# Causal cross-attention and expert-choice mixture-of-experts layer with a shared expert

A Trainium2 kernel in Tile, and a series of changes to it. Each change is traced through the code, then its result is given.

The attention phase projects keys, values and queries with matmuls split into high and low `float32r` parts, runs a causal softmax over 32 batches, and spills keys, values and outputs to DRAM tiles. The feed-forward phase walks token groups of up to three 128-row tiles. `job` runs eight steps of gate/up matmul, `mid` calls, the previous step's `down`, then `post` calls, so the next group's projection, layer norm, transposes and gate logits are interleaved with the running job. `Route` softmaxes the logits and picks 12 tokens per expert and batch; each expert gathers its rows from `K.xn` and scatter-adds weighted results into `K.out`. The last group is prepared early, parked in `K.xT`, and passed through the shared expert after all routed experts. Dependencies tracked by the framework order reads and writes, while `tc.manual_schedule` keeps PE, ScalarE, DVE and SP in printed order during this phase.

## The inputs

The reference program's inputs, by name, type and shape:

~~~text
x: float32 [32, 100, 512]
ctx_1024: float32 [32, 722, 512]
L0_xattn_WQ: float32 [512, 512]
L0_xattn_WK: float32 [512, 512]
L0_xattn_WV: float32 [512, 512]
L0_xattn_Wfc: float32 [512, 512]
L0_xattn_bfc: float32 [512]
L0_ffn_gate_w: float32 [16, 512]
L0_ffn_Wg: float32 [16, 1024, 512]
L0_ffn_Wu: float32 [16, 1024, 512]
L0_ffn_Wd: float32 [16, 512, 1024]
L0_ffn_Ws_g: float32 [1024, 512]
L0_ffn_Ws_u: float32 [1024, 512]
L0_ffn_Ws_d: float32 [512, 1024]
~~~

## The kernel

This version passes the check below.

~~~python
from contextlib import ExitStack, nullcontext
import concourse.bass as bass
import concourse.tile as tile
from concourse import mybir
from concourse._compat import with_exitstack
F32 = mybir.dt.float32
FR = mybir.dt.float32r
U32 = mybir.dt.uint32
AF = mybir.ActivationFunctionType
ALU = mybir.AluOpType
AX = mybir.AxisListType
PSUM = bass.MemoryType.PSUM
B, S, D, H, DK = 32, 100, 512, 16, 32
T = B * S
NE, CAP, FF = 16, 12, 1024
NC4 = D // 128
NFC = FF // 128
NSB = 8
SB = T // NSB
TCKW = dict(schedule_with_timeline_sim=True)
FB = dict(x1=6, xn=2, g=2, h=2)
KVB = [2, 2, 3, 3, 3, 3, 3, 3, 3]
KSTART = [sum(KVB[:j]) for j in range(len(KVB))]
KMAX = 384
KS = 1
FC_AT = 9
BUF = dict(cr=4, raw=6, cx=8, x=5, v=2, kk=2, kt=3, vt=2, q=3, p=5, pt=5, y=2, pj=2, sc=1, tr=2)
GROUPS = [3, 2, 3, 3, 3, 3, 3, 3, 2]
GMAX = 384
NSLOT = B * CAP
NST = NSLOT // 128
EPS = 1e-5
NEG = -3.0e38
ISCALE = 1.0 / (DK ** 0.5)
def f32(ap):
    return ap.bitcast(F32)
class Env:
    pass
def mm3(nc, out, terms, first=True, last=True, by_term=False):
    seq = [(t, p) for p in ((0, 0), (0, 1), (1, 0)) for t in terms]
    if by_term:
        seq = [(t, p) for t in terms for p in ((0, 0), (0, 1), (1, 0))]
    n = len(seq)
    for i, (t, (a, b)) in enumerate(seq):
        r = nc.tensor.matmul(out, t[0][a], t[1][b],
                             start=(first and i == 0), stop=(last and i == n - 1))
    return r.ins
def attention(tc, K, F):
    nc = tc.nc
    with ExitStack() as ctx, ExitStack() as kvctx:
        def pool(name, bufs, stack=ctx, **kw):
            return stack.enter_context(tc.tile_pool(name=name, bufs=bufs, **kw))
        wqp = pool("a_wq", 1)
        xn1 = pool("a_xn1", 1)
        ktp = pool("a_kt", BUF["kt"])
        qp = pool("a_q", BUF["q"])
        cst = pool("a_c", 1)
        stp = pool("a_st", 3)
        vp = pool("a_v", BUF["v"])
        pp = pool("a_p", BUF["p"])
        ptp = pool("a_pt", BUF["pt"])
        yp = pool("a_y", BUF["y"])
        wvp = pool("a_wv", 1, kvctx, side="right")
        vtp = pool("a_vt", BUF["vt"], kvctx, side="right")
        raw = pool("a_raw", BUF["raw"], kvctx, side="right")
        wkp = pool("a_wk", 1, kvctx, side="right")
        kkp = pool("a_kk", BUF["kk"], kvctx, side="right")
        crp = pool("a_cr", BUF["cr"], kvctx, side="right")
        cxp = pool("a_cx", BUF["cx"], kvctx, side="right")
        xp = pool("a_x", BUF["x"], kvctx, side="right")
        xnp = [pool("a_xn0", 1, kvctx, side="right"), xn1]
        scctx = ctx.enter_context(ExitStack())
        ps_kv = pool("a_kv", BUF["pj"], space=PSUM)
        ps_sc = pool("a_sc", BUF["sc"], scctx, space=PSUM, side="right")
        ps_ms = pool("a_ms", BUF["tr"], space=PSUM)
        mask = cst.tile([S, S], F32, name="mask")
        WH, WL = [], []
        for w, wpool in enumerate((wkp, wvp, wqp)):
            WH.append(wpool.tile([128, NC4, D], FR, name=f"wh{w}"))
            WL.append(wpool.tile([128, NC4, D], FR, name=f"wl{w}"))
        nsb = K.nsb
        def split(hi, lo, src, eng=None):
            nc.scalar.copy(hi, src)
            (eng or nc.vector).tensor_tensor(lo, src, f32(hi), ALU.subtract)
        def load_w(w, dk):
            r = raw.tile([128, D], F32, name="raw")
            nc.sync.dma_start(r, K.wA[w, :, dk, :])
            return r
        def split_w(w, dk, r):
            split(WH[w][:, dk, :], WL[w][:, dk, :], r)
        def load_wc(w, c):
            r = raw.tile([128, D], F32, name="raw")
            nc.sync.dma_start(r.rearrange("p (d n) -> p d n", d=NC4),
                              K.wA[w, :, :, c * 128:(c + 1) * 128])
            return r
        def split_wc(w, c, r, eng=None):
            cs = slice(c * 128, (c + 1) * 128)
            split(WH[w][:, :, cs], WL[w][:, :, cs], r.rearrange("p (d n) -> p d n", d=NC4), eng)
        cur = {}
        def ctx_load(j, d):
            t0, n = KSTART[j] * 128, KVB[j] * 128
            cr = crp.tile([128, KMAX], F32, name="cr")
            nc.sync.dma_start(cr[:, 0:n], K.ctxT[d, :, t0:t0 + n])
            cur["cr", j, d] = cr
        def ctx_split(j, d, eng=nc.gpsimd):
            n = KVB[j] * 128
            cr = cur.pop(("cr", j, d))
            h = cxp.tile([128, KMAX], FR, name="cxh")
            l = cxp.tile([128, KMAX], FR, name="cxl")
            nc.scalar.copy(h[:, 0:n], cr[:, 0:n])
            eng.tensor_tensor(l[:, 0:n], cr[:, 0:n], f32(h[:, 0:n]), ALU.subtract)
            cur.setdefault(("ch", j), []).append(h)
            cur.setdefault(("cl", j), []).append(l)
        def x_load(sb, b):
            if b == 0:
                cur["xh", sb] = xnp[sb % 2].tile([128, NC4, SB], FR, name="xnh")
                cur["xl", sb] = xnp[sb % 2].tile([128, NC4, SB], FR, name="xnl")
            xt = xp.tile([S, D], F32, name="xt")
            r0 = (sb * 4 + b) * S
            nc.sync.dma_start(xt, K.x[r0:r0 + S, :])
            cur["x", sb, b] = xt
        def x_stats(sb, b):
            st = stp.tile([S, 6], F32, name="bst")
            mv = stp.tile([S, 2], F32, name="mv")
            rs = stp.tile([S, 1], F32, name="rs")
            nc.vector.bn_stats(st, cur["x", sb, b])
            nc.vector.bn_aggr(mv, st)
            nc.gpsimd.tensor_scalar(rs, mv[:, 1:2], EPS, None, ALU.add)
            nc.gpsimd.tensor_tensor(rs, rs, K.nhalf[0:S, 0:1], ALU.pow)
            cur["mv", sb, b] = mv, rs
        def x_norm(sb, b):
            xt = cur["x", sb, b]
            mv, rs = cur["mv", sb, b]
            nc.vector.tensor_scalar(xt, xt, mv[:, 0:1], rs, ALU.subtract, ALU.mult)
        def x_turn(sb, b):
            xt = cur["x", sb, b]
            tp = ps_ms.tile([128, NC4, 128], F32, name="ms")
            for dk in range(NC4):
                nc.tensor.transpose(tp[:, dk, 0:S], xt[:, dk * 128:(dk + 1) * 128],
                                    K.ident[0:S, 0:S])
            cs = slice(b * S, (b + 1) * S)
            split(cur["xh", sb][:, :, cs], cur["xl", sb][:, :, cs], tp[:, :, 0:S])
        def vproj(j, i):
            ps = ps_kv.tile([128, D], F32, name="kv")
            cs = slice(i * 128, (i + 1) * 128)
            ch, cl = cur["ch", j], cur["cl", j]
            mm3(nc, ps, [((ch[d][:, cs], cl[d][:, cs]),
                          (WH[1][:, d, :], WL[1][:, d, :])) for d in range(NC4)],
                by_term=(j == 0))
            return ps
        def vkeep(j, i, ps):
            v = vtp.tile([128, D], F32, name="vt")
            nc.scalar.copy(v, ps)
            t0 = (KSTART[j] + i) * 128
            nc.sync.dma_start(K.vD[t0:t0 + 128, :], v)
        def kproj(j, c):
            n = KVB[j] * 128
            cs = slice(c * 128, (c + 1) * 128)
            ch, cl = cur["ch", j], cur["cl", j]
            pk = ps_kv.tile([128, D], F32, name="kv")
            mm3(nc, pk[:, 0:n], [((WH[0][:, d, cs], WL[0][:, d, cs]),
                                  (ch[d][:, 0:n], cl[d][:, 0:n])) for d in range(NC4)],
                by_term=(j == 0))
            return pk
        def kkeep(j, c, pk):
            t0, n = KSTART[j] * 128, KVB[j] * 128
            kk = kkp.tile([128, KMAX], F32, name="kk")
            nc.scalar.copy(kk[:, 0:n], pk[:, 0:n])
            nc.sync.dma_start(K.kD[:, c, t0:t0 + n], kk[:, 0:n])
        def kload(u):
            sb, c = divmod(u, NC4)
            kt = ktp.tile([128, SB], F32, name="kt")
            nc.sync.dma_start(kt, K.kD[:, c, sb * SB:(sb + 1) * SB])
            cur["k", u] = kt
        def vload(sb):
            v = vp.tile([S, 4, D], F32, name="v")
            nc.sync.dma_start(v, K.vD[sb * SB:(sb + 1) * SB, :].rearrange("(b s) d -> s b d", b=4))
            for b in range(4):
                cur["v", sb, b] = v[:, b, :]
        def qproj(u):
            sb, c = divmod(u, NC4)
            cs = slice(c * 128, (c + 1) * 128)
            nh, nl = cur["xh", sb], cur["xl", sb]
            pq = ps_kv.tile([128, D], F32, name="kv")
            mm3(nc, pq[:, 0:SB], [((WH[2][:, d, cs], WL[2][:, d, cs]),
                                   (nh[:, d, :], nl[:, d, :])) for d in range(NC4)])
            return pq
        def qkeep(u, pq):
            q = qp.tile([128, SB], F32, name="q")
            nc.scalar.copy(q, pq[:, 0:SB])
            cur["q", u] = q
        def scores(u):
            q, kt = cur["q", u], cur["k", u]
            sc = ps_sc.tile([S, 4, D], F32, name="sc")
            for b in range(4):
                cs = slice(b * S, (b + 1) * S)
                for h in range(4):
                    rows = slice(32 * h, 32 * h + 32)
                    nc.tensor.matmul(sc[:, h, cs], q[rows, cs], kt[rows, cs], start=True, stop=True)
            cur["sc", u] = sc
        def sm_max(u, hb):
            sc = cur["sc", u]
            p = pp.tile([S, 2, 4, S], F32, name="p")
            mx = stp.tile([S, 8], F32, name="mx")
            for bb in range(2):
                b = hb * 2 + bb
                cs = slice(b * S, (b + 1) * S)
                for h in range(4):
                    nc.vector.tensor_tensor_reduce(
                        out=p[:, bb, h, :], in0=sc[:, h, cs], in1=mask, scale=ISCALE,
                        scalar=NEG, op0=ALU.add, op1=ALU.max,
                        accum_out=mx[:, bb * 4 + h:bb * 4 + h + 1])
            pv = p.rearrange("p b h k -> p (b h) k")
            cur["p", u, hb] = p, pv, mx
        def sm_sub(u, hb):
            p, pv, mx = cur["p", u, hb]
            nc.gpsimd.tensor_tensor(pv, pv, mx[:, :, None].to_broadcast([S, 8, S]), ALU.subtract)
        def sm_exp(u, hb):
            pv = cur["p", u, hb][1]
            nc.scalar.activation(pv, pv, AF.Exp)
        def sm_sum(u, hb):
            p, pv, mx = cur["p", u, hb]
            sm = stp.tile([S, 8], F32, name="sm")
            nc.vector.tensor_reduce(sm, pv, AX.X, ALU.add)
            nc.vector.reciprocal(sm, sm)
            cur["sm", u, hb] = sm
        def sm_mul(u, hb):
            pv, sm = cur["p", u, hb][1], cur["sm", u, hb]
            nc.gpsimd.tensor_tensor(pv, pv, sm[:, :, None].to_broadcast([S, 8, S]), ALU.mult)
        def p_turn(u, b):
            p = cur["p", u, b // 2][0]
            tp = ps_ms.tile([128, NC4, 128], F32, name="ms")
            for h in range(4):
                nc.tensor.transpose(tp[0:S, h, 0:S], p[:, b % 2, h, :], K.ident[0:S, 0:S])
            cur["tp", u, b] = tp
        def p_keep(u, b):
            pt = ptp.tile([S, 4, S], F32, name="pt")
            nc.scalar.copy(pt, cur["tp", u, b][0:S, :, 0:S])
            cur["pt", u, b] = pt
        def values(u):
            sb, c = divmod(u, NC4)
            ys = ps_ms.tile([128, NC4, 128], F32, name="ms")
            for b in range(4):
                pt, v = cur["pt", u, b], cur["v", sb, b]
                for h in range(4):
                    d0 = c * 128 + 32 * h
                    nc.tensor.matmul(ys[32 * h:32 * h + 32, b, 0:S], v[:, d0:d0 + 32],
                                     pt[:, h, :], start=True, stop=True)
            cur["y", u] = ys
        def y_keep(u):
            sb, c = divmod(u, NC4)
            y = yp.tile([128, SB], F32, name="y")
            nc.scalar.copy(y.rearrange("p (b s) -> p b s", b=4), cur["y", u][:, :, 0:S])
            q = nc.scalar if u == nsb * NC4 - 1 else nc.sync
            q.dma_start(K.yD[c, :, sb * SB:(sb + 1) * SB], y)
        NU = nsb * NC4
        blocks = range(2, len(KVB))
        def prologue():
            nc.gpsimd.dma_start(mask, K.mask)
            wk = [load_wc(0, 0)]
            for d in range(NC4):
                ctx_load(0, d)
            wk += [load_wc(0, c) for c in range(1, NC4)]
            wv = [load_w(1, 0), load_w(1, 1)]
            split_wc(0, 0, wk[0])
            for d in range(NC4):
                ctx_split(0, d, nc.vector)
            wv.append(load_w(1, 2))
            for b in range(2):
                x_load(0, b)
            p0 = kproj(0, 0)
            split_wc(0, 1, wk[1])
            wv.append(load_w(1, 3))
            kkeep(0, 0, p0)
            p0 = kproj(0, 1)
            split_wc(0, 2, wk[2])
            split_wc(0, 3, wk[3])
            for b in range(2, 4):
                x_load(0, b)
            for d in range(NC4):
                ctx_load(1, d)
            wq = [load_wc(2, 0), load_wc(2, 1)]
            kkeep(0, 1, p0)
            p0 = kproj(0, 2)
            split_w(1, 0, wv[0])
            split_w(1, 1, wv[1])
            kkeep(0, 2, p0)
            p0 = kproj(0, 3)
            split_w(1, 2, wv[2])
            x_stats(0, 0)
            split_w(1, 3, wv[3])
            wq += [load_wc(2, 2), load_wc(2, 3)]
            kkeep(0, 3, p0)
            p0 = vproj(0, 0)
            x_norm(0, 0)
            x_stats(0, 1)
            x_stats(0, 2)
            x_norm(0, 1)
            x_stats(0, 3)
            for d in range(NC4):
                ctx_split(1, d, nc.vector)
            x_norm(0, 2)
            x_norm(0, 3)
            vkeep(0, 0, p0)
            p0 = vproj(0, 1)
            split_wc(2, 0, wq[0])
            for d in range(NC4):
                ctx_load(2, d)
            x_load(1, 0)
            vkeep(0, 1, p0)
            for c in range(NC4):
                kkeep(1, c, kproj(1, c))
                if c == 0:
                    for b in range(4):
                        x_turn(0, b)
                if c:
                    split_wc(2, c, wq[c], nc.gpsimd)
                    ctx_split(2, c - 1)
                else:
                    kload(0)
            ctx_load(3, 0)
            vkeep(1, 0, vproj(1, 0))
        with tc.manual_schedule():
            prologue()
            for u in range(NU):
                sb, c = divmod(u, NC4)
                mine, a, back = u < NU, u - 1, u - 2
                a = a if a >= 0 else None
                back = back if back >= 0 else None
                j, ck = divmod(u - KS, NC4)
                j += 2
                kv = mine and j in blocks
                vv = kv and ck < KVB[j]
                jn, d = divmod(u + NC4 - KS, NC4)
                jn += 2
                jl, dl = divmod(u + NC4 + 2 - KS, NC4)
                jl += 2
                xs = mine and sb + 1 < nsb
                end = u - (NU - 3)
                if mine:
                    if u > 0:
                        kload(u)
                    if jl in blocks and (jl, dl) != (3, 0):
                        ctx_load(jl, dl)
                    sn, bn = divmod(u + 5, NC4)
                    if sn < nsb:
                        x_load(sn, bn)
                if FC_AT <= u < FC_AT + NC4:
                    fr = load_w(3, u - FC_AT)
                if u == FC_AT + NC4:
                    F.load_consts()
                if end == 0:
                    F.chunk_load()
                    F.chunk_load()
                if end == 1:
                    pr.add(0)
                    pr.stats(0)
                    pr.rsqrt(0)
                if end == 2:
                    pr.add(2)
                    pr.stats(2)
                    pr.rsqrt(1)
                    pr.store(0)
                if a is not None:
                    scores(a)
                if u - 3 >= 0:
                    y_keep(u - 3)
                if a is not None:
                    sm_max(a, 0)
                    sm_sub(a, 0)
                    sm_max(a, 1)
                    sm_sub(a, 1)
                if end == 0:
                    pr.bias(0)
                if end == 1:
                    pr.bias(1)
                if end == 2:
                    pr.rsqrt(2)
                if mine:
                    qkeep(u, qproj(u))
                if a is not None:
                    sm_exp(a, 0)
                if end == 0:
                    pr.split_y(0)
                if back is not None:
                    p_turn(back, 0)
                    p_turn(back, 1)
                    p_keep(back, 0)
                    p_keep(back, 1)
                if xs:
                    x_stats(sb + 1, c)
                if end == 0:
                    pr.split_y(1)
                if end == 2:
                    pr.norm(1)
                if a is not None:
                    sm_exp(a, 1)
                    sm_sum(a, 0)
                    sm_mul(a, 0)
                if kv:
                    kkeep(j, ck, kproj(j, ck))
                if end == 1:
                    pr.fc(1)
                    pr.norm(0)
                    F.chunk_split(0, 0)
                if end == 2:
                    pr.turn(0)
                    pr.norm(2)
                if mine and c == 1:
                    vload(sb)
                if back is not None:
                    p_turn(back, 2)
                    p_turn(back, 3)
                    p_keep(back, 2)
                    p_keep(back, 3)
                if xs:
                    x_norm(sb + 1, c)
                if a is not None:
                    sm_sum(a, 1)
                    sm_mul(a, 1)
                if end == 0:
                    pr.split_y(2)
                if end == 1:
                    pr.bias(2, nc.vector)
                    pr.add(1)
                    pr.stats(1)
                if mine and jn in blocks:
                    ctx_split(jn, d)
                if FC_AT <= u < FC_AT + NC4:
                    F.fc_split(u - FC_AT, fr)
                if u == 0:
                    vkeep(1, 1, vproj(1, 1))
                if vv:
                    vkeep(j, ck, vproj(j, ck))
                if xs:
                    x_turn(sb + 1, c)
                if end == 0:
                    pr.fc(0)
                if end == 1:
                    pr.fc(2)
                if end == 2:
                    F.chunk_split(0, 1)
                    pr.turn(1)
                if back is not None:
                    values(back)
                if end == -1:
                    kvctx.close()
                    F.open_first()
                    pr = F.prep(0, lambda: ps_kv.tile([128, D], F32, name="kv"),
                                lambda: ps_ms.tile([128, NC4, 128], F32, name="ms"))
                    pr.load_y()
                    for i in range(pr.nt):
                        pr.load_x(i)
            last = NU - 1
            pr.store(1)
            scores(last)
            y_keep(last - 2)
            for hb in range(2):
                sm_max(last, hb)
                sm_sub(last, hb)
            for b in range(4):
                p_turn(last - 1, b)
                p_keep(last - 1, b)
            pr.turn(2)
            values(last - 1)
            for hb in range(2):
                sm_exp(last, hb)
                sm_sum(last, hb)
                sm_mul(last, hb)
                if hb == 0:
                    y_keep(last - 1)
                    pr.logits()
                    F.chunk_split(0, 2)
            pr.store(2)
            F.chunk_split(1)
            scctx.close()
            F.open_gu()
            F.begin(pr.done())
            pr.tokens()
            for b in range(4):
                p_turn(last, b)
                p_keep(last, b)
            F.begun()
            values(last)
            y_keep(last)
class FeedForward:
    def __init__(self, tc, K, top):
        self.tc, self.K, self.nc = tc, K, tc.nc
        self.starts = [sum(GROUPS[:g]) for g in range(len(GROUPS))]
        self.sw, self.raws, self.asked, self.nxt = {}, {}, 0, 0
        self.pend = self.late = None
        self.scat = {}
        def pool(name, bufs):
            return top.enter_context(tc.tile_pool(name=name, bufs=bufs, side="right"))
        wfp = pool("f_wf", 1)
        self.wfh = wfp.tile([128, NC4, D], FR, name="wfh")
        self.wfl = wfp.tile([128, NC4, D], FR, name="wfl")
        self.bfc = wfp.tile([128, D], F32, name="bfc")
        self.base = wfp.tile([128, 4], F32, name="base")
        self.gr = wfp.tile([128, NC4, NE], F32, name="gr")
        self.gw = wfp.tile([128, NC4, 64], FR, name="gw")
        self.LG = wfp.tile([128, T // 128, NE], F32, name="LG")
        self.stacks = [top.enter_context(ExitStack()) for _ in range(3)]
    def load_consts(self):
        nc, K, gw, gr = self.nc, self.K, self.gw, self.gr
        nc.sync.dma_start(self.bfc, K.bfc)
        nc.sync.dma_start(self.base, K.base)
        nc.sync.dma_start(gr, K.gwT)
        nc.gpsimd.memset(f32(gw), 0.0)
        nc.scalar.copy(gw[:, :, 0:NE], gr)
        nc.vector.tensor_tensor(gw[:, :, 32:32 + NE], gr, f32(gw[:, :, 0:NE]), ALU.subtract)
    def fc_split(self, d, r):
        nc = self.nc
        nc.scalar.copy(self.wfh[:, d, :], r)
        nc.vector.tensor_tensor(self.wfl[:, d, :], r, f32(self.wfh[:, d, :]), ALU.subtract)
    def pool(self, k, name, bufs, **kw):
        return self.stacks[k].enter_context(
            self.tc.tile_pool(name=name, bufs=bufs, reuse_waits="tile", **kw))
    def open_first(self):
        def pool(name, bufs):
            return self.pool(0, name, bufs, side="right")
        self.stp = pool("f_st", 4)
        self.bigp = pool("f_big", 2)
        self.yp = pool("f_y", 1)
        self.rawp = pool("f_raw", 2)
        self.x1p = pool("f_x1", FB["x1"])
        self.xnp = pool("f_xn", FB["xn"])
        self.wp = [pool("f_w0", 1), pool("f_w1", 1)]
        self.xtp = [pool("f_xt0", 1)]
        self.gp = pool("f_g", FB["g"])
        self.hp = pool("f_h", FB["h"])
    def open_gu(self):
        self.ps_gu = self.pool(1, "f_gu", 3, space=PSUM, side="right")
    def open_rest(self):
        def pool(name, bufs, **kw):
            return self.pool(2, name, bufs, **kw)
        self.wp += [pool(f"f_w{f}", 1) for f in range(2, NFC)]
        self.xtp.append(pool("f_xt1", 1))
        self.cst = pool("f_c", 1)
        self.ps_m = pool("f_m", 2, space=PSUM)
        self.ps_dn = pool("f_dn", 3, space=PSUM)
    def xt_tiles(self):
        p = self.xtp[self.nxt % 2]
        self.nxt += 1
        return (p.tile([128, NC4, GMAX], FR, name="xh"), p.tile([128, NC4, GMAX], FR, name="xl"))
    def chunk_load(self):
        n = self.asked
        if n < NFC * (self.K.ne + 2):
            self.raws[n] = self.rawp.tile([128, 3 * D], F32, name="wraw")
            e = n // NFC % (self.K.ne + 1)
            self.nc.sync.dma_start(self.raws[n], self.K.wE[e, n % NFC])
            self.asked += 1
    def chunk_split(self, n, part=None):
        nc, f = self.nc, n % NFC
        if n not in self.sw:
            hl = self.wp[f].tile([128, 2, 3 * D], FR, name=f"whl{f}")
            self.sw[n] = hl[:, 0, :], hl[:, 1, :]
        h, l = self.sw[n]
        r = self.raws[n]
        cs = slice(0, 3 * D) if part is None else slice(part * D, (part + 1) * D)
        nc.scalar.copy(h[:, cs], r[:, cs])
        nc.vector.tensor_tensor(l[:, cs], r[:, cs], f32(h[:, cs]), ALU.subtract)
        if part in (None, 2):
            self.chunk_load()
    def prep(self, g, pm=None, pt=None):
        if pm is None:
            pm = lambda: self.ps_m.tile([128, D], F32, name="m")
            pt = lambda: pm().rearrange("p (c t) -> p c t", c=NC4)
        return Prep(self, g, pm, pt)
    def gate_up(self, n, xh, xl, nt):
        return self.hidden(nt, *self.gate_up_mm(n, xh, xl, nt))
    def gate_up_mm(self, n, xh, xl, nt):
        nc, t = self.nc, nt * 128
        wh, wl = self.sw[n]
        pg = self.ps_gu.tile([128, D], F32, name="gu")
        pu = self.ps_gu.tile([128, D], F32, name="gu")
        for o, p in ((0, pg), (D, pu)):
            mm3(nc, p[:, 0:t], [((wh[:, o + d * 128:o + d * 128 + 128],
                                  wl[:, o + d * 128:o + d * 128 + 128]),
                                 (xh[:, d, 0:t], xl[:, d, 0:t])) for d in range(NC4)])
        return pg, pu, wh, wl
    def hidden(self, nt, pg, pu, wh, wl):
        nc, t = self.nc, nt * 128
        g = self.gp.tile([128, GMAX], F32, name="g")
        nc.scalar.activation(g[:, 0:t], pg[:, 0:t], AF.Gelu)
        nc.vector.tensor_tensor(g[:, 0:t], g[:, 0:t], pu[:, 0:t], ALU.mult)
        hh = self.hp.tile([128, GMAX], FR, name="hh")
        hl = self.hp.tile([128, GMAX], FR, name="hl")
        nc.scalar.copy(hh[:, 0:t], g[:, 0:t])
        nc.vector.tensor_tensor(hl[:, 0:t], g[:, 0:t], f32(hh[:, 0:t]), ALU.subtract)
        return hh, hl, wh, wl
    def down(self):
        if not self.pend:
            return
        acc, f, nt, sink, (hh, hl, wh, wl) = self.pend
        self.pend = None
        for i in range(nt):
            cs = slice(i * 128, (i + 1) * 128)
            if f == 0:
                acc.append(self.ps_dn.tile([128, D], F32, name="dn"))
            mm3(self.nc, acc[i], [((hh[:, cs], hl[:, cs]), (wh[:, 2 * D:], wl[:, 2 * D:]))],
                first=(f == 0), last=(f == NFC - 1))
            if f == NFC - 1:
                sink(i, acc[i])
    def begin(self, ready):
        self.ready = {0: ready}
        xh, xl, x1s = ready
        self.started = self.gate_up_mm(0, xh, xl, GROUPS[0])
    def begun(self):
        self.started = self.hidden(GROUPS[0], *self.started)
    def job(self, e, xh, xl, nt, sink, mid, post):
        acc = []
        for f in range(NFC):
            if self.started:
                parts, self.started = self.started, None
            else:
                parts = self.gate_up(e * NFC + f, xh, xl, nt)
            for p in mid.get(f, []):
                p()
            self.down()
            self.pend = acc, f, nt, sink, parts
            for p in post.get(f, []):
                p()
    def run(self):
        self.open_rest()
        ng = len(GROUPS) - 1
        def at(d, f, *calls):
            d.setdefault(f, []).extend(calls)
        for g in range(ng):
            mid, post = {}, {}
            if g == 0:
                for f in range(NFC - 2):
                    at(post, f, lambda f=f: self.chunk_split(f + 2))
            if g + 1 < ng:
                p = self.prep(g + 1)
                z = 0
                if g + 2 == ng:
                    z = 2
                    q = Late(self, ng)
                    at(post, 0, q.split_y)
                    at(mid, 1, lambda: q.fc(0))
                    at(mid, 2, lambda: q.fc(1))
                    for i in range(q.nt):
                        at(post, 1 + i, lambda q=q, i=i: q.ln(i))
                        at(post, 2 + i, lambda q=q, i=i: q.store(i))
                        at(mid, 3 + i, lambda q=q, i=i: q.turn(i))
                    at(mid, 5, q.logits)
                    at(post, 5, q.tokens)
                at(post, z, p.load_y, *[lambda i=i: p.load_x(i) for i in range(p.nt)])
                at(post, z + 1, *[lambda i=i: p.bias(i) for i in range(p.nt)])
                at(post, z + 1, p.split_y)
                for i in range(p.nt):
                    f = z + 2 + i
                    at(mid, f, lambda p=p, i=i: p.fc(i))
                    at(post, f, lambda p=p, i=i: p.ln(i))
                    at(post, min(f + 1, 7), lambda p=p, i=i: p.store(i))
                    at(mid, min(f + 2, 7), lambda p=p, i=i: p.turn(i))
                if z == 0:
                    at(mid, 7, p.logits)
                    at(post, 7, p.tokens)
            if g + 3 == ng:
                q = Late(self, ng)
                at(post, 6, q.load_y)
                at(post, 7, q.bias)
            if g == ng - 1:
                r = self.route = Route(self)
                at(mid, 0, p.logits)
                at(post, 0, p.tokens, lambda: Route.softmax(self))
                at(mid, 1, lambda: r.turn(0, 12))
                at(mid, 2, lambda: r.turn(12, 12), lambda: r.turn(24, 1))
                at(post, 2, r.load)
                at(post, 3, *[lambda j=j: r.top(j) for j in range(4)], r.exchange)
                at(mid, 5, r.slots)
                at(post, 5, lambda: self.gather(0, r))
                for i in range(NST):
                    at(mid, 7, lambda i=i: self.gturn(0, i))
                for f in range(1, NFC):
                    at(post, f, lambda f=f: self.chunk_split(NFC + f - 1))
            xh, xl, x1s = self.ready.pop(g)
            self.job(0, xh, xl, GROUPS[g], self.shared_sink(self.starts[g], x1s), mid, post)
            if g + 1 < ng:
                self.ready[g + 1] = p.done()
        for e in range(self.K.ne):
            mid, post = {}, {}
            if e + 1 < self.K.ne:
                at(post, 0, lambda: self.gather(e + 1, r))
                for i in range(NST):
                    at(mid, 3 + i, lambda i=i: self.gturn(e + 1, i))
            else:
                at(post, 0, self.late.load)
            at(post, 0, lambda: self.chunk_split(NFC * (e + 2) - 1))
            for f in range(1, NFC):
                at(post, f, lambda f=f: self.chunk_split(NFC * (e + 2) + f - 1))
            xh, xl = self.xg
            self.job(e + 1, xh, xl, NST, self.expert_sink(e), mid, post)
        q, ne = self.late, self.K.ne
        xh, xl = self.xg
        self.job(ne + 1, xh, xl, q.nt, q.sink, {},
                 {0: [lambda: self.chunk_split(NFC * (ne + 2) - 1)], 5: [q.load_out]})
        self.down()
    def shared_sink(self, t0, x1s):
        def sink(i, ps):
            self.nc.vector.tensor_tensor(x1s[i], ps, x1s[i], ALU.add)
            self.nc.sync.dma_start(self.K.out[(t0 + i) * 128:(t0 + i + 1) * 128, :], x1s[i])
        return sink
    def gather(self, e, r):
        nc = self.nc
        self.gx = self.bigp.tile([128, NST, D], F32, name="big")
        for j in range(NST):
            i = e * NST + j
            nc.gpsimd.indirect_dma_start(
                out=self.gx[:, j, :], out_offset=None, in_=self.K.xn,
                in_offset=bass.IndirectOffsetOnAxis(ap=r.isl[:, i:i + 1], axis=0))
    def gturn(self, e, j):
        nc = self.nc
        if j == 0:
            self.xg = self.xt_tiles()
        xh, xl = self.xg
        tp = self.ps_m.tile([128, D], F32, name="m")
        for d in range(NC4):
            nc.tensor.transpose(tp[:, d * 128:(d + 1) * 128],
                                self.gx[:, j, d * 128:(d + 1) * 128], self.K.ident)
        tv = tp.rearrange("p (c t) -> p c t", c=NC4)
        cs = slice(j * 128, (j + 1) * 128)
        nc.scalar.copy(xh[:, :, cs], tv)
        nc.vector.tensor_tensor(xl[:, :, cs], tv, f32(xh[:, :, cs]), ALU.subtract)
    def expert_sink(self, e):
        nc, tc, scat, r = self.nc, self.tc, self.scat, self.route
        def sink(j, ps):
            i = e * NST + j
            o = self.x1p.tile([128, D], F32, name="x1")
            nc.scalar.activation(o, ps, AF.Copy, scale=r.wsl[:, i:i + 1])
            ins = nc.gpsimd.indirect_dma_start(
                out=self.K.out, out_offset=bass.IndirectOffsetOnAxis(ap=r.isl[:, i:i + 1], axis=0),
                in_=o, in_offset=None, compute_op=ALU.add).ins
            for x in scat.get(e, []):
                tc.declare_no_dep(ins, x, reason="one expert's slots are different tokens")
            for x in scat.get(e - 1, []):
                tc.add_manual_dep(ins, x.name, mybir.DependencyInfo(
                    mybir.DependencyClass.Sync, mybir.DependencyReason.DATA))
            scat.setdefault(e, []).append(ins)
        return sink
class Prep:
    def __init__(self, F, g, pm, pt):
        self.F, self.pm, self.pt = F, pm, pt
        self.t0, self.nt = F.starts[g], GROUPS[g]
        self.xb, self.ps, self.mv, self.xn = {}, {}, {}, {}
        self.xh = None
    def load_y(self):
        F, n, t0 = self.F, self.nt * 128, self.t0
        self.yr = F.bigp.tile([128, NC4, GMAX], F32, name="big")
        F.nc.sync.dma_start(self.yr[:, :, 0:n],
                            F.K.yD[:, :, t0 * 128:t0 * 128 + n].rearrange("c p t -> p c t"))
    def split_y(self, i=None):
        nc, yr, n = self.F.nc, self.yr, self.nt * 128
        if not i:
            self.yh = self.F.yp.tile([128, NC4, GMAX], FR, name="yh")
            self.yl = self.F.yp.tile([128, NC4, GMAX], FR, name="yl")
        cs = slice(0, n) if i is None else slice(i * 128, (i + 1) * 128)
        nc.scalar.copy(self.yh[:, :, cs], yr[:, :, cs])
        nc.vector.tensor_tensor(self.yl[:, :, cs], yr[:, :, cs], f32(self.yh[:, :, cs]), ALU.subtract)
    def rows(self, i):
        return slice((self.t0 + i) * 128, (self.t0 + i + 1) * 128)
    def load_x(self, i):
        self.xb[i] = self.F.x1p.tile([128, D], F32, name="x1")
        self.F.nc.sync.dma_start(self.xb[i], self.F.K.x[self.rows(i), :])
    def bias(self, i, eng=None):
        (eng or self.F.nc.gpsimd).tensor_tensor(self.xb[i], self.xb[i], self.F.bfc, ALU.add)
    def fc(self, i):
        F, cs = self.F, slice(i * 128, (i + 1) * 128)
        self.ps[i] = self.pm()
        mm3(F.nc, self.ps[i], [((self.yh[:, d, cs], self.yl[:, d, cs]),
                                (F.wfh[:, d, :], F.wfl[:, d, :])) for d in range(NC4)])
    def add(self, i):
        self.F.nc.vector.tensor_tensor(self.xb[i], self.ps.pop(i), self.xb[i], ALU.add)
    def stats(self, i):
        F, nc = self.F, self.F.nc
        st = F.stp.tile([128, 6], F32, name="bst")
        mv = F.stp.tile([128, 2], F32, name="mv")
        nc.vector.bn_stats(st, self.xb[i])
        nc.vector.bn_aggr(mv, st)
        self.mv[i] = mv
    def rsqrt(self, i):
        F, nc = self.F, self.F.nc
        rs = F.stp.tile([128, 1], F32, name="rs")
        nc.gpsimd.tensor_scalar(rs, self.mv[i][:, 1:2], EPS, None, ALU.add)
        nc.gpsimd.tensor_tensor(rs, rs, F.K.nhalf[:, 0:1], ALU.pow)
        self.mv[i] = self.mv[i], rs
    def norm(self, i):
        F, nc = self.F, self.F.nc
        mv, rs = self.mv[i]
        xn = F.xnp.tile([128, D], F32, name="xn")
        nc.vector.tensor_scalar(xn, self.xb[i], mv[:, 0:1], rs, ALU.subtract, ALU.mult)
        self.xn[i] = xn
    def ln(self, i):
        self.add(i)
        self.stats(i)
        self.rsqrt(i)
        self.norm(i)
    def store(self, i):
        self.F.nc.sync.dma_start(self.F.K.xn[self.rows(i), :], self.xn[i])
    def turn(self, i):
        F, nc, cs = self.F, self.F.nc, slice(i * 128, (i + 1) * 128)
        if self.xh is None:
            self.xh, self.xl = F.xt_tiles()
        tv = self.pt()
        for d in range(NC4):
            nc.tensor.transpose(tv[:, d, :], self.xn[i][:, d * 128:(d + 1) * 128], F.K.ident)
        nc.scalar.copy(self.xh[:, :, cs], tv)
        nc.vector.tensor_tensor(self.xl[:, :, cs], tv, f32(self.xh[:, :, cs]), ALU.subtract)
    def logits(self):
        F, nc, n = self.F, self.F.nc, self.nt * 128
        lg = self.pm()
        for t, xx in enumerate((self.xh, self.xl)):
            for d in range(NC4):
                nc.tensor.matmul(lg[0:64, 0:n], F.gw[:, d, :], xx[:, d, 0:n],
                                 start=(t == 0 and d == 0), stop=(t == 1 and d == NC4 - 1))
        lt = F.yp.tile([NE, D], F32, name="so")
        nc.scalar.copy(lt[:, 0:n], lg[32:32 + NE, 0:n])
        nc.vector.tensor_tensor(lt[:, 0:n], lt[:, 0:n], lg[0:NE, 0:n], ALU.add)
        self.lt = lt
    def tokens(self):
        F, nc, nt, t0 = self.F, self.F.nc, self.nt, self.t0
        tk = self.pm()
        for i in range(nt):
            nc.tensor.transpose(tk[:, i * NE:(i + 1) * NE], self.lt[:, i * 128:(i + 1) * 128],
                                F.K.ident[0:NE, 0:NE])
        nc.vector.tensor_copy(F.LG[:, t0:t0 + nt, :],
                              tk[:, 0:nt * NE].rearrange("p (i e) -> p i e", e=NE))
    def done(self):
        return self.xh, self.xl, [self.xb[i] for i in range(self.nt)]
class Late(Prep):
    def __init__(self, F, g):
        if F.late is None:
            F.late = self
            m = lambda: F.ps_m.tile([128, D], F32, name="m")
            super().__init__(F, g, m, lambda: m().rearrange("p (c t) -> p c t", c=NC4))
        else:
            self.__dict__ = F.late.__dict__
    def load_y(self):
        F = self.F
        super().load_y()
        x = F.bigp.tile([128, NC4, GMAX], F32, name="big").rearrange("p c t -> p (c t)")
        for i in range(self.nt):
            self.xb[i] = x[:, i * D:(i + 1) * D]
            F.nc.sync.dma_start(self.xb[i], F.K.x[self.rows(i), :])
    def bias(self):
        for i in range(self.nt):
            super().bias(i)
    def store(self, i):
        super().store(i)
        self.F.nc.sync.dma_start(self.F.K.out[self.rows(i), :], self.xb[i])
    def tokens(self):
        super().tokens()
        n = self.nt * 128
        for k, t in enumerate((self.xh, self.xl)):
            self.F.nc.sync.dma_start(self.F.K.xT[k], f32(t[:, :, 0:n]))
    def load(self):
        F, n = self.F, self.nt * 128
        F.xg = F.xt_tiles()
        for k, t in enumerate(F.xg):
            F.nc.sync.dma_start(f32(t[:, :, 0:n]), F.K.xT[k])
    def load_out(self):
        F = self.F
        self.o = []
        for i in range(self.nt):
            o = F.x1p.tile([128, D], F32, name="x1")
            F.nc.sync.dma_start(o, F.K.out[self.rows(i), :])
            self.o.append(o)
    def sink(self, i, ps):
        F = self.F
        F.nc.vector.tensor_tensor(self.o[i], ps, self.o[i], ALU.add)
        F.nc.sync.dma_start(F.K.out[self.rows(i), :], self.o[i])
class Route:
    def __init__(self, F):
        self.F, self.nc = F, F.nc
    @staticmethod
    def softmax(F):
        nc, LG, NT = F.nc, F.LG, T // 128
        sm = F.cst.tile([128, 2, NT], F32, name="rsm")
        nc.vector.tensor_reduce(sm[:, 0], LG, AX.X, ALU.max)
        nc.vector.tensor_tensor(LG, LG, sm[:, 0, :, None].to_broadcast([128, NT, NE]), ALU.subtract)
        nc.scalar.activation(LG, LG, AF.Exp)
        nc.vector.tensor_reduce(sm[:, 1], LG, AX.X, ALU.add)
        nc.vector.reciprocal(sm[:, 1], sm[:, 1])
        nc.vector.tensor_tensor(LG, LG, sm[:, 1, :, None].to_broadcast([128, NT, NE]), ALU.mult)
    def turn(self, b0, nb):
        F, nc = self.F, self.nc
        so = F.bigp.tile([128, NC4, GMAX], F32, name="big").rearrange("p c t -> p (c t)")
        for t0 in range(0, nb, 4):
            nt = min(4, nb - t0)
            tb = F.ps_m.tile([128, D], F32, name="m")
            for i in range(nt):
                nc.tensor.transpose(tb[0:NE, i * 128:(i + 1) * 128], F.LG[:, b0 + t0 + i, :],
                                    F.K.ident)
            nc.vector.tensor_copy(so[0:NE, t0 * 128:(t0 + nt) * 128], tb[0:NE, 0:nt * 128])
        nc.sync.dma_start(F.K.sD[:, b0 * 128:(b0 + nb) * 128], so[0:NE, 0:nb * 128])
    def load(self):
        F, nc = self.F, self.nc
        sc = F.bigp.tile([128, NC4, GMAX], F32, name="big")
        self.sv, self.s2 = sc[:, :, 0:S], sc[:, :, S:2 * S]
        nc.sync.dma_start(self.sv, F.K.sD.rearrange("e (b t) -> (e b) t", t=S)
                          .rearrange("(p j) t -> p j t", j=4))
        self.v8 = F.cst.tile([128, 4, 16], F32, name="v8")
        self.i8 = F.cst.tile([128, 4, 16], U32, name="i8")
    def top(self, j):
        nc, v8, i8, sv, s2 = self.nc, self.v8, self.i8, self.sv, self.s2
        nc.vector.max(v8[:, j, 0:8], sv[:, j, :])
        nc.vector.max_index(i8[:, j, 0:8], v8[:, j, 0:8], sv[:, j, :])
        nc.vector.match_replace(s2[:, j, :], v8[:, j, 0:8], sv[:, j, :], -1.0)
        nc.vector.max(v8[:, j, 8:16], s2[:, j, :])
        nc.vector.max_index(i8[:, j, 8:16], v8[:, j, 8:16], s2[:, j, :])
    def exchange(self):
        F, nc = self.F, self.nc
        pk = F.cst.tile([128, 2, 4, CAP], F32, name="pk")
        nc.vector.tensor_copy(pk[:, 0], self.v8[:, :, 0:CAP])
        nc.vector.tensor_copy(pk[:, 1], self.i8[:, :, 0:CAP])
        nc.vector.tensor_tensor(pk[:, 1], pk[:, 1],
                                F.base[:, :, None].to_broadcast([128, 4, CAP]), ALU.add)
        nc.sync.dma_start(F.K.rD.rearrange("t (p s) -> p t s", p=128),
                          pk.rearrange("p t j c -> p t (j c)"))
        self.rr = F.cst.tile([NE * NST, 2, 128], F32, name="rr")
        nc.sync.dma_start(self.rr, F.K.rD.rearrange("t (i l) -> i t l", l=128))
    def slots(self):
        F, nc, n = self.F, self.nc, NE * NST
        ps = F.ps_m.tile([128, D], F32, name="m")
        for t in range(2):
            nc.tensor.transpose(ps[:, t * n:(t + 1) * n], self.rr[:, t, :], F.K.ident[0:n, 0:n])
        self.wsl = F.cst.tile([128, n], F32, name="wsl")
        self.isl = F.cst.tile([128, n], U32, name="isl")
        nc.vector.tensor_copy(self.wsl, ps[:, 0:n])
        nc.vector.tensor_copy(self.isl, ps[:, n:2 * n])
@with_exitstack
def tile_kernel(ctx, tc, x, ctxT, wA, wE, bfc, gwT, ident, mask, base, out):
    nc = tc.nc
    K = Env()
    K.nsb, K.ne = NSB, NE
    K.x, K.ctxT, K.wA, K.wE, K.bfc, K.gwT, K.mask, K.base, K.out = \
        x, ctxT, wA, wE, bfc, gwT, mask, base, out
    dram = ctx.enter_context(tc.tile_pool(name="dram", bufs=1, space=bass.MemoryType.DRAM))
    K.kD = dram.tile([128, NC4, T], F32, name="kD")
    K.vD = dram.tile([T, D], F32, name="vD")
    K.yD = dram.tile([NC4, 128, T], F32, name="yD")
    K.xn = dram.tile([T, D], F32, name="xnD")
    K.xT = dram.tile([2, 128, NC4, GROUPS[-1] * 128], F32, name="xTD")
    K.sD = dram.tile([NE, T], F32, name="sD")
    K.rD = dram.tile([2, NE * NSLOT], F32, name="rD")
    top = ctx.enter_context(tc.tile_pool(name="top", bufs=1))
    K.ident = top.tile([128, 128], F32, name="ident")
    K.nhalf = top.tile([128, 4], F32, name="nhalf")
    nc.scalar.dma_start(K.ident, ident)
    nc.vector.memset(K.nhalf, -0.5)
    F = FeedForward(tc, K, ctx)
    attention(tc, K, F)
    E = mybir.EngineType
    with tc.manual_schedule(engines={E.PE, E.Activation, E.DVE, E.SP}):
        F.run()
def kernel(**inputs):
    import numpy as np
    import concourse.bacc as bacc
    from concourse.bass_utils import run_bass_kernel_spmd
    g = {k: np.asarray(v) for k, v in inputs.items()}
    a, m = "L0_xattn_", "L0_ffn_"
    def kxm(w):
        return w.T.reshape(NC4, 128, -1).transpose(1, 0, 2)
    def chunks(wg, wu, wd):
        parts = []
        for w in (wg, wu):
            t = w.reshape(NFC, 128, NC4, 128).transpose(0, 3, 2, 1)
            parts.append(t.reshape(NFC, 128, D))
        parts.append(wd.T.reshape(NFC, 128, D))
        return np.concatenate(parts, axis=2)
    wE = [chunks(g[m + "Ws_g"], g[m + "Ws_u"], g[m + "Ws_d"])]
    for e in range(NE):
        wE.append(chunks(g[m + "Wg"][e], g[m + "Wu"][e], g[m + "Wd"][e]))
    ctx = g["ctx_1024"][:, :S]
    rows = np.arange(128)[:, None] * 4 + np.arange(4)[None, :]
    arrays = {
        "x": g["x"].reshape(T, D),
        "ctxT": ctx.reshape(T, NC4, 128).transpose(1, 2, 0),
        "wA": np.stack([kxm(g[a + n]) for n in ("WK", "WV", "WQ", "Wfc")]),
        "wE": np.stack(wE),
        "bfc": np.broadcast_to(g[a + "bfc"], (128, D)),
        "gwT": kxm(g[m + "gate_w"]),
        "ident": np.eye(128, dtype=np.float32),
        "mask": np.where(np.tril(np.ones((S, S), bool)), 0.0, -1e30).astype(np.float32),
        "base": ((rows % B) * S).astype(np.float32),
    }
    arrays = {k: np.ascontiguousarray(v) for k, v in arrays.items()}
    nc = bacc.Bacc("TRN2", target_bir_lowering=False, num_devices=1)
    args = [nc.dram_tensor(k, list(v.shape), F32, kind="ExternalInput").ap() for k, v in arrays.items()]
    args.append(nc.dram_tensor("out_0_dram", [T, D], F32, kind="ExternalOutput").ap())
    with tile.TileContext(nc, **TCKW) as tc:
        tile_kernel(tc, *args)
    r = run_bass_kernel_spmd(nc, [arrays], core_ids=[0])
    return r.results[0]["out_0_dram"].reshape(B, S, D)
~~~

## The check

Each version is built for the chip and then run in the instruction-level simulator with its race detector on. The run must end, and the outputs must be finite and agree with the reference within bounds. A version can fail by a data race (a PSUM bank conflict among them), a semaphore race, a deadlock, NaN or inf, wrong values, a read of memory that it has not written, or a refusal by the build. The simulator fills memory that was never written with NaN and refuses most reads of bytes that still belong to an earlier tile. Tile gives a tile its slot at its first write; tiles of one tag take their slots in the order in which the code first writes them, while other ready work may be reordered; a deadlock over slots is found when the kernel is built.

## Change 1, to the kernel above

~~~diff
--- before.py
+++ after.py
@@ -623,80 +623,58 @@
                 p()
     def run(self):
         self.open_rest()
-        ng = len(GROUPS) - 1
-        def at(d, f, *calls):
-            d.setdefault(f, []).extend(calls)
-        for g in range(ng):
+        ng = len(GROUPS)
+        for g, nt in enumerate(GROUPS):
             mid, post = {}, {}
+            def at(d, f, *calls):
+                d.setdefault(f, []).extend(calls)
             if g == 0:
                 for f in range(NFC - 2):
                     at(post, f, lambda f=f: self.chunk_split(f + 2))
             if g + 1 < ng:
                 p = self.prep(g + 1)
-                z = 0
-                if g + 2 == ng:
-                    z = 2
-                    q = Late(self, ng)
-                    at(post, 0, q.split_y)
-                    at(mid, 1, lambda: q.fc(0))
-                    at(mid, 2, lambda: q.fc(1))
-                    for i in range(q.nt):
-                        at(post, 1 + i, lambda q=q, i=i: q.ln(i))
-                        at(post, 2 + i, lambda q=q, i=i: q.store(i))
-                        at(mid, 3 + i, lambda q=q, i=i: q.turn(i))
-                    at(mid, 5, q.logits)
-                    at(post, 5, q.tokens)
-                at(post, z, p.load_y, *[lambda i=i: p.load_x(i) for i in range(p.nt)])
-                at(post, z + 1, *[lambda i=i: p.bias(i) for i in range(p.nt)])
-                at(post, z + 1, p.split_y)
+                at(post, 0, p.load_y, *[lambda i=i: p.load_x(i) for i in range(p.nt)])
+                at(post, 1, *[lambda i=i: p.bias(i) for i in range(p.nt)])
+                at(post, 1, p.split_y)
                 for i in range(p.nt):
-                    f = z + 2 + i
-                    at(mid, f, lambda p=p, i=i: p.fc(i))
-                    at(post, f, lambda p=p, i=i: p.ln(i))
-                    at(post, min(f + 1, 7), lambda p=p, i=i: p.store(i))
-                    at(mid, min(f + 2, 7), lambda p=p, i=i: p.turn(i))
-                if z == 0:
-                    at(mid, 7, p.logits)
-                    at(post, 7, p.tokens)
-            if g + 3 == ng:
-                q = Late(self, ng)
-                at(post, 6, q.load_y)
-                at(post, 7, q.bias)
+                    at(mid, 2 + i, lambda p=p, i=i: p.fc(i))
+                    at(post, 2 + i, lambda p=p, i=i: p.ln(i))
+                    at(post, 3 + i, lambda p=p, i=i: p.store(i))
+                    at(mid, 4 + i, lambda p=p, i=i: p.turn(i))
+                at(mid, 7, p.logits)
+                at(post, 7, p.tokens)
             if g == ng - 1:
-                r = self.route = Route(self)
-                at(mid, 0, p.logits)
-                at(post, 0, p.tokens, lambda: Route.softmax(self))
-                at(mid, 1, lambda: r.turn(0, 12))
-                at(mid, 2, lambda: r.turn(12, 12), lambda: r.turn(24, 1))
-                at(post, 2, r.load)
-                at(post, 3, *[lambda j=j: r.top(j) for j in range(4)], r.exchange)
-                at(mid, 5, r.slots)
-                at(post, 5, lambda: self.gather(0, r))
+                r = Route(self)
+                at(mid, 0, lambda: r.turn(0, 12))
+                at(mid, 1, lambda: r.turn(12, 12), lambda: r.turn(24, 1))
+                at(post, 1, r.load)
+                at(post, 2, *[lambda j=j: r.top(j) for j in range(4)], r.exchange)
+                at(mid, 4, r.slots)
+                at(post, 4, lambda: self.gather(0, r))
                 for i in range(NST):
                     at(mid, 7, lambda i=i: self.gturn(0, i))
                 for f in range(1, NFC):
                     at(post, f, lambda f=f: self.chunk_split(NFC + f - 1))
             xh, xl, x1s = self.ready.pop(g)
-            self.job(0, xh, xl, GROUPS[g], self.shared_sink(self.starts[g], x1s), mid, post)
+            self.job(0, xh, xl, nt, self.shared_sink(self.starts[g], x1s), mid, post)
             if g + 1 < ng:
                 self.ready[g + 1] = p.done()
+            if g + 2 == ng:
+                Route.softmax(self)
+        self.route = r
         for e in range(self.K.ne):
             mid, post = {}, {}
             if e + 1 < self.K.ne:
                 at(post, 0, lambda: self.gather(e + 1, r))
                 for i in range(NST):
                     at(mid, 3 + i, lambda i=i: self.gturn(e + 1, i))
+                at(post, 0, lambda: self.chunk_split(NFC * (e + 2) - 1))
+                for f in range(1, NFC):
+                    at(post, f, lambda f=f: self.chunk_split(NFC * (e + 2) + f - 1))
             else:
-                at(post, 0, self.late.load)
-            at(post, 0, lambda: self.chunk_split(NFC * (e + 2) - 1))
-            for f in range(1, NFC):
-                at(post, f, lambda f=f: self.chunk_split(NFC * (e + 2) + f - 1))
+                at(post, 0, lambda: self.chunk_split(NFC * (e + 2) - 1))
             xh, xl = self.xg
             self.job(e + 1, xh, xl, NST, self.expert_sink(e), mid, post)
-        q, ne = self.late, self.K.ne
-        xh, xl = self.xg
-        self.job(ne + 1, xh, xl, q.nt, q.sink, {},
-                 {0: [lambda: self.chunk_split(NFC * (ne + 2) - 1)], 5: [q.load_out]})
         self.down()
     def shared_sink(self, t0, x1s):
         def sink(i, ps):
@@ -942,7 +920,6 @@
     K.vD = dram.tile([T, D], F32, name="vD")
     K.yD = dram.tile([NC4, 128, T], F32, name="yD")
     K.xn = dram.tile([T, D], F32, name="xnD")
-    K.xT = dram.tile([2, 128, NC4, GROUPS[-1] * 128], F32, name="xTD")
     K.sD = dram.tile([NE, T], F32, name="sD")
     K.rD = dram.tile([2, NE * NSLOT], F32, name="rD")
     top = ctx.enter_context(tc.tile_pool(name="top", bufs=1))
~~~

The change drops the separate Late job and its K.xT buffer, so all nine groups run the same shared-expert loop, with Route.softmax after the second-to-last job and routing inside the last. Two things are to be checked: whether LG and K.xn are complete before softmax and gather(0) read them, and whether chunk_load, still bounded by ne + 2, leaves only rawp tiles that nothing needs.

`LG` has 25 columns of tiles, and the nine groups sum to 25. `pr.tokens()` writes group 0's columns during attention, and job g writes group g+1's at `at(post, 7, p.tokens)` for g = 0 to 7. `Route.softmax(self)` is called when `g + 2 == ng`, after job 7, and tracked accesses to `LG` put it behind all nine writes. `K.xn` is stored by attention for group 0 and at posts 3 to 5 of jobs 0 to 7. `gather(0, r)` stands at post 4 of job 8 and waits for those stores, so both sources are complete.

`chunk_split` is called for chunks 0 to 135, ending with expert 15's post 0. Two loads run ahead and each split asks for one more, so loads reach 137. Since 136 // 8 % 17 is 0, loads 136 and 137 read row 0 of `wE`, a valid row, into the two `rawp` slots that splits 134 and 135 have finished reading. The shared weights stay in `whl0` to `whl7` until job 8, where post f, for f = 1 to 7, replaces chunk f-1 after its `down()`; chunk 7 is replaced at expert 0's post 0, after its own. No later job needs them.

Verdict: it passes the check.

Result: the version passed the check.

## Change 2, to the kernel above

~~~diff
--- before.py
+++ after.py
@@ -650,11 +650,11 @@
                 at(post, z + 1, *[lambda i=i: p.bias(i) for i in range(p.nt)])
                 at(post, z + 1, p.split_y)
                 for i in range(p.nt):
-                    f = z + 2 + i
+                    f = min(z + 2 + i, 5)
                     at(mid, f, lambda p=p, i=i: p.fc(i))
                     at(post, f, lambda p=p, i=i: p.ln(i))
-                    at(post, min(f + 1, 7), lambda p=p, i=i: p.store(i))
-                    at(mid, min(f + 2, 7), lambda p=p, i=i: p.turn(i))
+                    at(post, f + 1, lambda p=p, i=i: p.store(i))
+                    at(mid, f + 2, lambda p=p, i=i: p.turn(i))
                 if z == 0:
                     at(mid, 7, p.logits)
                     at(post, 7, p.tokens)
@@ -854,12 +854,12 @@
         super().tokens()
         n = self.nt * 128
         for k, t in enumerate((self.xh, self.xl)):
-            self.F.nc.sync.dma_start(self.F.K.xT[k], f32(t[:, :, 0:n]))
+            self.F.nc.sync.dma_start(self.F.K.xT[k], t[:, :, 0:n])
     def load(self):
         F, n = self.F, self.nt * 128
         F.xg = F.xt_tiles()
         for k, t in enumerate(F.xg):
-            F.nc.sync.dma_start(f32(t[:, :, 0:n]), F.K.xT[k])
+            F.nc.sync.dma_start(t[:, :, 0:n], F.K.xT[k])
     def load_out(self):
         F = self.F
         self.o = []
~~~

The change caps the step of the next group's fc and ln at 5, and drops the f32 views from the K.xT transfers in Late.tokens and Late.load. Two things are to be checked: whether ln(2) can get an xn slot at post 5 when turn(0) follows at mid 6, and whether the nc.sync DMAs between FR tiles and F32 K.xT need no cast.

With z = 2 the three steps become 4, 5 and 5. `ln(2)` needs a third `xn` tile from two slots, and the first is freed by `store(0)` at post 5 and `turn(0)` at mid 6. On PE those transposes follow step 6's gate/up matmuls, which need nothing from `ln(2)`, so that slot by itself can come. The cap has another effect: `p.fc(1)` and `p.fc(2)` both follow `q.logits` in mid 5 and hold both `ps_m` slots until their `add`. On DVE each `add` stands behind the `tensor_copy` of `q.tokens`, whose `tk` needs one of those slots. That circle is found only when the traced kernel is scheduled.

`q.tokens` issues `self.F.nc.sync.dma_start(self.F.K.xT[k], t[:, :, 0:n])`. Here `t` is an `FR` tile and `K.xT` is `F32`. The Trainium skill's page "DMA: Bandwidth & Descriptors" counts differing source and destination dtypes as a cast and allows casts only from GpSimd. `nc.sync` is not that queue. This call is traced in job 6, before any scheduling and before `Late.load`'s `F32` to `FR` transfer, so the build refuses the store.

Verdict: the build refuses it.

Result: the version was refused by the build.

~~~text
ValueError: only gpsimd can initiate dmas that cast (dtypes that differ, or float32r to float32r), but attempted to cast in_=AP(tensor=Tile(name='xh_8903', shape=VecI64([128, 4, 384]), dtype=dt.float32r, base_partition=0, manual_sbuf_range=None, manual_base_name=None, donated_from=None), offset=0, ap=[[1536, 128], [384, 4], [1, 256]], const_val=None, runtime_checks=(), dep_tracking_offset=None) to out=AP(tensor=Tile(name='xTD_61', shape=VecI64([2, 128, 4, 256]), dtype=dt.float32, base_partition=0, manual_sbuf_range=None, manual_base_name=None, donated_from=None), offset=0, ap=[[1024, 128], [256, 4], [1, 256]], const_val=None, runtime_checks=(), dep_tracking_offset=None)
  line 957, in tile_kernel: F.run()
  line 680, in run: self.job(0, xh, xl, GROUPS[g], self.shared_sink(self.starts[g], x1s), mid, post)
  line 623, in job: p()
[cut]
~~~

## Change 3, to the kernel above

~~~diff
--- before.py
+++ after.py
@@ -635,17 +635,16 @@
                 p = self.prep(g + 1)
                 z = 0
                 if g + 2 == ng:
-                    z = 2
-                    q = Late(self, ng)
-                    at(post, 0, q.split_y)
-                    at(mid, 1, lambda: q.fc(0))
-                    at(mid, 2, lambda: q.fc(1))
+                    z = 1
+                    q = self.late
                     for i in range(q.nt):
-                        at(post, 1 + i, lambda q=q, i=i: q.ln(i))
-                        at(post, 2 + i, lambda q=q, i=i: q.store(i))
-                        at(mid, 3 + i, lambda q=q, i=i: q.turn(i))
-                    at(mid, 5, q.logits)
-                    at(post, 5, q.tokens)
+                        at(mid, i, lambda i=i: q.fc(i))
+                        at(post, i, lambda i=i: q.ln(i))
+                        at(post, 1 + i, lambda i=i: q.store(i))
+                        at(mid, 2 + i, lambda i=i: q.turn(i))
+                    at(post, 3, q.keep)
+                    at(mid, 4, q.logits)
+                    at(post, 4, q.tokens)
                 at(post, z, p.load_y, *[lambda i=i: p.load_x(i) for i in range(p.nt)])
                 at(post, z + 1, *[lambda i=i: p.bias(i) for i in range(p.nt)])
                 at(post, z + 1, p.split_y)
@@ -659,16 +658,18 @@
                     at(mid, 7, p.logits)
                     at(post, 7, p.tokens)
             if g + 3 == ng:
-                q = Late(self, ng)
-                at(post, 6, q.load_y)
-                at(post, 7, q.bias)
+                q = self.late = Late(self, ng)
+                at(post, 5, q.load_y)
+                at(post, 6, q.bias)
+                at(post, 7, q.split_y)
             if g == ng - 1:
                 r = self.route = Route(self)
                 at(mid, 0, p.logits)
                 at(post, 0, p.tokens, lambda: Route.softmax(self))
-                at(mid, 1, lambda: r.turn(0, 12))
-                at(mid, 2, lambda: r.turn(12, 12), lambda: r.turn(24, 1))
-                at(post, 2, r.load)
+                at(mid, 1, lambda: r.turn(0, 8))
+                at(post, 1, lambda: r.turn(8, 4, True), lambda: r.turn(12, 4))
+                at(mid, 2, lambda: r.turn(16, 8, True))
+                at(post, 2, lambda: r.turn(24, 1, True), r.load)
                 at(post, 3, *[lambda j=j: r.top(j) for j in range(4)], r.exchange)
                 at(mid, 5, r.slots)
                 at(post, 5, lambda: self.gather(0, r))
@@ -831,12 +832,8 @@
         return self.xh, self.xl, [self.xb[i] for i in range(self.nt)]
 class Late(Prep):
     def __init__(self, F, g):
-        if F.late is None:
-            F.late = self
-            m = lambda: F.ps_m.tile([128, D], F32, name="m")
-            super().__init__(F, g, m, lambda: m().rearrange("p (c t) -> p c t", c=NC4))
-        else:
-            self.__dict__ = F.late.__dict__
+        m = lambda: F.ps_m.tile([128, D], F32, name="m")
+        super().__init__(F, g, m, lambda: m().rearrange("p (c t) -> p c t", c=NC4))
     def load_y(self):
         F = self.F
         super().load_y()
@@ -850,8 +847,7 @@
     def store(self, i):
         super().store(i)
         self.F.nc.sync.dma_start(self.F.K.out[self.rows(i), :], self.xb[i])
-    def tokens(self):
-        super().tokens()
+    def keep(self):
         n = self.nt * 128
         for k, t in enumerate((self.xh, self.xl)):
             self.F.nc.sync.dma_start(self.F.K.xT[k], f32(t[:, :, 0:n]))
@@ -874,6 +870,7 @@
 class Route:
     def __init__(self, F):
         self.F, self.nc = F, F.nc
+        self.so = None
     @staticmethod
     def softmax(F):
         nc, LG, NT = F.nc, F.LG, T // 128
@@ -884,17 +881,23 @@
         nc.vector.tensor_reduce(sm[:, 1], LG, AX.X, ALU.add)
         nc.vector.reciprocal(sm[:, 1], sm[:, 1])
         nc.vector.tensor_tensor(LG, LG, sm[:, 1, :, None].to_broadcast([128, NT, NE]), ALU.mult)
-    def turn(self, b0, nb):
+    def turn(self, b0, nb, store=False):
         F, nc = self.F, self.nc
-        so = F.bigp.tile([128, NC4, GMAX], F32, name="big").rearrange("p c t -> p (c t)")
-        for t0 in range(0, nb, 4):
-            nt = min(4, nb - t0)
+        if self.so is None:
+            self.so = F.bigp.tile([128, NC4, GMAX], F32, name="big").rearrange("p c t -> p (c t)")
+            self.at = b0
+        for t0 in range(b0, b0 + nb, 4):
+            nt = min(4, b0 + nb - t0)
+            o = (t0 - self.at) * 128
             tb = F.ps_m.tile([128, D], F32, name="m")
             for i in range(nt):
-                nc.tensor.transpose(tb[0:NE, i * 128:(i + 1) * 128], F.LG[:, b0 + t0 + i, :],
-                                    F.K.ident)
-            nc.vector.tensor_copy(so[0:NE, t0 * 128:(t0 + nt) * 128], tb[0:NE, 0:nt * 128])
-        nc.sync.dma_start(F.K.sD[:, b0 * 128:(b0 + nb) * 128], so[0:NE, 0:nb * 128])
+                nc.tensor.transpose(tb[0:NE, i * 128:(i + 1) * 128], F.LG[:, t0 + i, :], F.K.ident)
+            nc.vector.tensor_copy(self.so[0:NE, o:o + nt * 128], tb[0:NE, 0:nt * 128])
+        if store:
+            n = b0 + nb - self.at
+            nc.sync.dma_start(F.K.sD[:, self.at * 128:(self.at + n) * 128],
+                              self.so[0:NE, 0:n * 128])
+            self.so = None
     def load(self):
         F, nc = self.F, self.nc
         sc = F.bigp.tile([128, NC4, GMAX], F32, name="big")
~~~

The change moves the late group's preparation and the last regular group's one or more steps earlier, adds Late.keep, and lets several Route.turn calls share one so tile. Two things are to be checked: whether p.turn(0) at mid 5 can obtain its xh/xl slots while the running job's gate_up calls remain, and whether so is stored to every column of sD before r.load.

Group g takes `xtp[nxt % 2]`, so group 6 sits in `f_xt0`, one slot. In job 6 `q.turn(0)` takes `f_xt1` with `nxt` 7, and `p.turn(0)` takes `f_xt0` with `nxt` 8. With z = 1 that call stands at mid 5, and job 6 still reads group 6's `xh` in the gate/up matmuls of steps 6 and 7. The ScalarE copy into the new `xh` therefore waits for step 7's matmuls.

Mid 5 runs `p.turn(0)` and then `p.fc(2)`, filling both `ps_m` slots. The first is held until the blocked copy and the DVE subtract that reads its result. The second is held until `add(2)`, behind that subtract on DVE. PE completes step 6's matmuls and meets `p.turn(1)` at mid 6, whose transposes need a third `m` tile. Step 7's matmuls stand behind them on PE, which closes the circle.

The `so` tiles cover the 128-token tiles 0–11, 12–23 and 24 of `LG`. Each is stored by the call with `True` before `r.load`, so `sD` is filled completely. That code belongs to job 7, behind the circle.

Verdict: it deadlocks.

Result: the version deadlocked.

~~~text
DeadlockException: Deadlock detected!
Tile xh_9077 (needed by I-9084, InstTensorCopy from kernel.py::810) is waiting for a slot of tag 'xh' (without tag= or offset=, a tile's tag is its name) of pool 'f_xt0' (bufs=1); all of that tag's slots are held by xh_8468.
Tile m_9152 (needed by I-9153, InstMatmult from kernel.py::809) is waiting for a slot of tag 'm' (without tag= or offset=, a tile's tag is its name) of pool 'f_m' (bufs=2); all of that tag's slots are held by m_9079, m_9086.
If the tiles on a line above must be live at the same time, raise bufs= for their tag or give some of them another tag.
  line 996, in kernel: with tile.TileContext(nc, **TCKW) as tc:
~~~

## Change 4, to the kernel above

~~~diff
--- before.py
+++ after.py
@@ -942,7 +942,7 @@
     K.vD = dram.tile([T, D], F32, name="vD")
     K.yD = dram.tile([NC4, 128, T], F32, name="yD")
     K.xn = dram.tile([T, D], F32, name="xnD")
-    K.xT = dram.tile([2, 128, NC4, GROUPS[-1] * 128], F32, name="xTD")
+    K.xT = dram.tile([2, 128, NC4, GROUPS[-1] * 128], FR, name="xTD")
     K.sD = dram.tile([NE, T], F32, name="sD")
     K.rD = dram.tile([2, NE * NSLOT], F32, name="rD")
     top = ctx.enter_context(tc.tile_pool(name="top", bufs=1))
~~~

The change declares the DRAM tile K.xT as FR instead of F32, leaving the f32 views in Late.tokens and Late.load as they are. Two things are to be checked: whether the nc.sync store from f32(t) into FR K.xT is a transfer that queue may carry, and whether Late.load's DMA from K.xT into its f32 view returns the same values.

`Late.tokens` loops over `self.xh` and `self.xl`, which `xt_tiles` allocates as `FR`, and passes `f32(t[:, :, 0:n])`, a bitcast to `F32`, as the source. The destination `self.F.K.xT[k]` now has dtype `FR`. Both are 4 bytes wide, yet the dtypes differ. The Trainium skill's page "DMA: Bandwidth & Descriptors" defines a cast as a source dtype unlike the destination's and adds that a float32r destination always casts. It ties such transfers to SWDGE, the path of DMAs issued from GpSimd. A DMA issued from `nc.sync` goes through HWDGE, so this store is not one that queue may carry.

`Late.load` runs in the other direction, with `FR` `K.xT[k]` as source and `f32(t[:, :, 0:n])` as destination. Its dtypes differ too, again on `nc.sync`. The order of tracing decides which is met. `q.tokens` is placed at post 5 of job 6, where `g + 2 == ng`, and `self.late.load` at post 0 of expert 15's job. The store for k = 0 is reached first, and the build stops there before any value could be read back.

Verdict: the build refuses it.

Result: the version was refused by the build.

~~~text
ValueError: only gpsimd can initiate dmas that cast (dtypes that differ, or float32r to float32r), but attempted to cast in_=AP(tensor=Tile(name='xh_8903', shape=VecI64([128, 4, 384]), dtype=dt.float32, base_partition=0, manual_sbuf_range=None, manual_base_name=None, donated_from=None), offset=0, ap=[[1536, 128], [384, 4], [1, 256]], const_val=None, runtime_checks=(), dep_tracking_offset=None) to out=AP(tensor=Tile(name='xTD_61', shape=VecI64([2, 128, 4, 256]), dtype=dt.float32r, base_partition=0, manual_sbuf_range=None, manual_base_name=None, donated_from=None), offset=0, ap=[[1024, 128], [256, 4], [1, 256]], const_val=None, runtime_checks=(), dep_tracking_offset=None)
  line 957, in tile_kernel: F.run()
  line 680, in run: self.job(0, xh, xl, GROUPS[g], self.shared_sink(self.starts[g], x1s), mid, post)
  line 623, in job: p()
[cut]
~~~

## Change 5, to the kernel above

~~~diff
--- before.py
+++ after.py
@@ -686,17 +686,13 @@
                 at(post, 0, lambda: self.gather(e + 1, r))
                 for i in range(NST):
                     at(mid, 3 + i, lambda i=i: self.gturn(e + 1, i))
+                at(post, 0, lambda: self.chunk_split(NFC * (e + 2) - 1))
+                for f in range(1, NFC):
+                    at(post, f, lambda f=f: self.chunk_split(NFC * (e + 2) + f - 1))
             else:
-                at(post, 0, self.late.load)
-            at(post, 0, lambda: self.chunk_split(NFC * (e + 2) - 1))
-            for f in range(1, NFC):
-                at(post, f, lambda f=f: self.chunk_split(NFC * (e + 2) + f - 1))
+                at(post, 0, lambda: self.chunk_split(NFC * (e + 2) - 1))
             xh, xl = self.xg
             self.job(e + 1, xh, xl, NST, self.expert_sink(e), mid, post)
-        q, ne = self.late, self.K.ne
-        xh, xl = self.xg
-        self.job(ne + 1, xh, xl, q.nt, q.sink, {},
-                 {0: [lambda: self.chunk_split(NFC * (ne + 2) - 1)], 5: [q.load_out]})
         self.down()
     def shared_sink(self, t0, x1s):
         def sink(i, ps):
~~~

The change removes Late.load, the final shared-expert job for the last group and the weight splits that fed it, while the late group's preparation stays. Two things are to be checked: whether the last group's rows of K.out still receive every term the reference has, and whether the chunk_load calls and K.xT stores that remain may go unread.

Group 8 starts at tile 23 and has two tiles, so it owns rows 2944 to 3199. Its preparation loads `x`, adds `bfc` and the projected attention output, and `Late.store` writes that sum to `K.out`. The shared expert reaches `K.out` in two ways. `shared_sink` adds it for the groups of `for g in range(ng)`, and `ng` is 8, so these are groups 0 to 7. For group 8 it came from `self.job(ne + 1, xh, xl, q.nt, q.sink, ...)`, where `sink` added `ps` to the rows read by `load_out`. The diff deletes that job. `expert_sink` still scatter-adds the routed experts, so the 256 rows stay finite but lack the whole shared-expert term.

The last split is chunk 135, at post 0 of expert 15. The loads reach 137, and 136 and 137 fetch row 0 of `wE` into slots that splits 134 and 135 have released. The `K.xT` stores read finished `xh` and `xl` tiles. Both leftovers may go unread without harm. The missing term leaves 256 of 3200 output rows with wrong values.

Verdict: it gives wrong values.

Result: the version gave wrong values.

~~~text
output 0 (32, 100, 512): relative error 2.635e-01 (under 2e-2 is asked for); farthest at (30, 74, 291): -8.311697006225586 for -96.40817260742188
~~~
